# A change to a kernel

A Trainium2 kernel in raw Bass. Each change is traced through the code before it is run; then its result is given, and at the end why.

## The inputs

From the reference program:

~~~python
kernel_name = 'mk_adaln_ffn_d1_seqx_r2_bef02c'
_drawn_inputs = setup_inputs
def setup_inputs(seed: int=0):
    np.random.seed(seed)
    _w = jnp.asarray
    def _rec_inputs():
        import jax
        import jax.numpy as jnp
        _rk = jax.random.key(seed)
        x = -0.000125 + 0.9999 * jax.random.normal(jax.random.fold_in(_rk, 1), (8, 512, 2048), jnp.float32)
        _lenS = 512 - jax.random.randint(jax.random.fold_in(_rk, 7), (8,), 0, max(1, 512 // 4) + 1, jnp.int32)
        _lenS2 = 512 - jax.random.randint(jax.random.fold_in(_rk, 8), (8,), 0, max(1, 512 // 4) + 1, jnp.int32)
        itok_B_3_7 = jax.random.randint(jax.random.fold_in(_rk, 11), (8,), 3, 8, jnp.int32)
        return (x, itok_B_3_7)
    x, itok_B_3_7 = _rec_inputs()
    def _L0_cond_setup():
        import jax, jax.numpy as jnp
        import numpy as np
        RANK = 16
        ALPHA = 16.0
        SCALING = ALPHA / RANK
        N_ADAPTERS = 8
        IN_F = 2048
        OUT_F = 2048
        BATCH = 4
        SEQ = 1024
        key = jax.random.key(seed)
        kx, ka, kb, ki = jax.random.split(key, 4)
        x = jax.random.normal(kx, (BATCH, SEQ, IN_F), dtype=jnp.float32)
        A = jax.random.normal(ka, (N_ADAPTERS, OUT_F, RANK), dtype=jnp.float32) * 0.02
        B = jax.random.normal(kb, (N_ADAPTERS, RANK, IN_F), dtype=jnp.float32) * 0.02
        adapter_ids = jax.random.randint(ki, (BATCH,), 0, N_ADAPTERS, dtype=jnp.int32)
        return {'x': x, 'A': A, 'B': B, 'adapter_ids': adapter_ids}
    _L0_cond_all = _L0_cond_setup()
    _L0_cond_in = {k: v for k, v in _L0_cond_all.items() if k in ('A', 'B')}
    del _L0_cond_all
    def _L0_ffn_setup():
        import jax, jax.numpy as jnp
        import numpy as np
        TOP_K = 2
        SCALING = 32.0 / 64.0
        key = jax.random.key(seed)
        ks = jax.random.split(key, 6)
        Bsz, S, Din, Dout, R, E = (4, 1024, 2048, 2048, 64, 16)
        x = jax.random.normal(ks[0], (Bsz, S, Din), dtype=jnp.float32)
        base_w = jax.random.normal(ks[1], (Dout, Din), dtype=jnp.float32) * 0.02
        base_b = jax.random.normal(ks[2], (Dout,), dtype=jnp.float32) * 0.02
        A = jax.random.normal(ks[3], (R, Din), dtype=jnp.float32) * (1.0 / np.sqrt(Din))
        B = jax.random.normal(ks[4], (E, Dout, R), dtype=jnp.float32) * 0.02
        router_w = jax.random.normal(ks[5], (E, Din), dtype=jnp.float32) * 0.02
        return {'x': x, 'base_w': base_w, 'base_b': base_b, 'A': A, 'B': B, 'router_w': router_w}
    _L0_ffn_all = _L0_ffn_setup()
    _L0_ffn_in = {k: v for k, v in _L0_ffn_all.items() if k in ('base_w', 'base_b', 'A', 'B', 'router_w')}
    del _L0_ffn_all
    return {'x': x, 'itok_B_3_7': itok_B_3_7, 'L0_cond_A': _L0_cond_in['A'], 'L0_cond_B': _L0_cond_in['B'], 'L0_ffn_base_w': _L0_ffn_in['base_w'], 'L0_ffn_base_b': _L0_ffn_in['base_b'], 'L0_ffn_A': _L0_ffn_in['A'], 'L0_ffn_B': _L0_ffn_in['B'], 'L0_ffn_router_w': _L0_ffn_in['router_w']}
def setup_inputs(seed=0):
    import zlib
    import numpy as np
    out = dict(_drawn_inputs(seed))
    spreads = {}
    factors = {'L0_ffn_base_b': 2.768, 'L0_ffn_A': 8.0, 'L0_ffn_B': 8.0, 'L0_ffn_router_w': 8.0}
    for name, (base, spread) in spreads.items():
        noise = np.random.default_rng([zlib.crc32(name.encode()), seed]).standard_normal(out[name].shape)
        drawn = base * np.exp(spread * noise) if base else spread * noise
        out[name] = jnp.asarray(drawn.astype(out[name].dtype))
    for name, factor in factors.items():
        out[name] = (out[name] * factor).astype(out[name].dtype)
    return out
~~~

## The kernel

This version passes the check below. Parts that the changes do not touch are left out, as marked.

~~~python
from contextlib import ExitStack
import concourse.bass as bass
from concourse import mybir
F32 = mybir.dt.float32
F32R = mybir.dt.float32r
I32 = mybir.dt.int32
U32 = mybir.dt.uint32
ALU = mybir.AluOpType
ACT = mybir.ActivationFunctionType
AX = mybir.AxisListType
P = 128
BANK = 512
RING = 8
XRING = 8
def adaln_ffn(nc, x, itok, cond_A, cond_B, base_w, base_b, ffn_A, ffn_B, router_w, out):
    NB, T, D = x.shape
    NAD, _, RK = cond_A.shape
    E, O, R = ffn_B.shape
    NT = T // P
    NC = D // BANK
    KD = D // P
    KC = KD // NC
    OC = O // BANK
    EH = E // 2
    NP = E // 2
    MT = OC * NT
    assert T == BANK and NB * RK == P and NAD * RK == P and 2 * R == P and EH * RK == P and D == O
    W_GROUPS = O // (NT * P)
    PIECES = 2 * W_GROUPS
    NW = PIECES * KD
    TB_R, TB = 2 * RK, 3 * RK
    SQ = 32
    RS = (R + E + SQ - 1) // SQ
    NQ = P // SQ
    XD = D // NQ // 2
    BK = 2 * RK
    ET = BANK // P
    EG = 4
    GROUPS = E // EG * OC
    PER_C = E // EG
    WB = 4
    WN = BANK // 2
    x_v = x.rearrange("b (t p) d -> b p t d", p=P)
    out_v = out.rearrange("b (t p) d -> b p t d", p=P)
    w_q = base_w.rearrange("(g t l) (q d) -> g q l t d", t=WN // SQ, l=SQ, q=NQ)
    bexp_v = ffn_B.rearrange("(i a q) (c p t) r -> c q i p a (t r)", q=2, a=EG, c=OC, t=ET)
    condb_v = cond_B.rearrange("n k d -> (n k) d").rearrange("(t l) (q d) -> q l t d", l=SQ, q=NQ)
    ffna_v = ffn_A.rearrange("(t l) (q d) -> q l t d", l=SQ, q=NQ)
    x_0 = x[0].rearrange("(t l) (q d) -> q l t d", l=SQ, q=NQ)
    x_q = x.rearrange("b (t l) (q g d) -> b g q l t d", l=SQ, q=NQ, g=2)
    condA_q = cond_A.rearrange("n (q a l r) k -> n q l a (r k)", q=NQ, l=SQ, r=2)
    with ExitStack() as ctx:
        def sb(name, shape, dt=F32):
            return ctx.enter_context(nc.sbuf_tensor(name, shape, dt))
        def sem(name):
            return ctx.enter_context(nc.semaphore(name))
        def f32(ap):
            return ap.bitcast(F32)
        g_dram = nc.dram_tensor("g_hilo", (2, P, O), F32, kind="Internal").ap()
        xbuf = [sb(f"xbuf{q}", [P, NT, D]) for q in range(2)]
        xres = xbuf[1]
        xquad = xbuf[0][:, :, :].rearrange("p t d -> p (t d)").rearrange("p (g t d) -> p g t d", g=2, d=XD)
        bexpT = sb("bexpT", [P, OC, NP, BANK])
        with (nc.sbuf_tensor("early", [P, 2, RING, WN], F32) as early,
              nc.sbuf_tensor("early_u", [P, 2, 2, EG, ET * R], F32) as early_u):
            wT = early[:, 0, :, :]
            e_early = [early_u[:, q, l, :, :] for q, l in ((1, 0), (1, 1), (0, 1))]
            a_t = early[:, 1, :, :].rearrange("p l o -> p (l o)").rearrange("p (s m) -> p s m", s=KD)
        h_r = sb("h_r", [P, 2, 2, 2, BANK], F32R)
        u_r = sb("u_r", [P, 2, 2, 2, T], F32R)
        sbx_r = sb("sbx_r", [P, 2, T], F32R)
        gm_r = sb("gm_r", [P, O], F32R)
        xT = sb("xT", [P, XRING, T])
        bT = sb("bT", [P, KD, NB // 2, BK])
        table = sb("table", [P, NB, TB])
        cur = sb("cur", [P, 2, TB])
        tmp = sb("tmp", [P, 2, T])
# ... lines 78 to 80 left out
        spread = sb("spread", [P, 2, P])
        pick = sb("pick", [P, 2, RK])
        mask = sb("mask", [P, 2])
        iota_e = sb("iota_e", [P, E])
        tok = sb("tok", [1, NB], I32)
        mx = sb("mx", [P, NT])
        ex = sb("ex", [P, NT, E])
        ssum = sb("ssum", [P, NT])
        rs = sb("rs", [P, NT])
        top = sb("top", [P, NT, 8])
        sel = xT[:, 0, 0:NT * 2 * E].rearrange("p (t k e) -> p t k e", t=NT, k=2)
        comb = xT[:, 1, 0:NT * E].rearrange("p (t e) -> p t e", t=NT)
        wt2 = xT[:, 1, 128:128 + 2 * NT].rearrange("p (t k) -> p t k", t=NT)
        topf = xT[:, 1, 256:256 + 2 * NT].rearrange("p (t k) -> p t k", t=NT)
        topi = xT[:, 1, 384:384 + 8 * NT].bitcast(U32).rearrange("p (t k) -> p t k", t=NT)
        combk = xT[:, 2:4, :].rearrange("p a (t e k) -> p (a t) e k", e=E, k=RK)
        flat = bexpT[:, :, :, :].rearrange("p c a o -> p (c a o)")
        def carve(at, n):
            return flat[:, at:at + n]
        conda_q = carve(0, D).rearrange("p (n a f) -> p n a f", n=NAD, f=2 * RK)
        condb_q = carve(D, D).rearrange("p (t d) -> p t d", t=P // SQ)
        ffna_q = carve(2 * D, RS * BANK).rearrange("p (t d) -> p t d", t=RS)
        ffnaT = carve(3 * D, KD * RS * SQ).rearrange("p (s m) -> p s m", s=KD)
        xquad0 = carve(4 * D, 4 * D).rearrange("p (t d) -> p t d", d=BANK)
        e_in = e_early + [xT[:, XRING // 2:XRING // 2 + 2, :].rearrange("p a t -> p (a t)")
                          .rearrange("p (a m) -> p a m", a=EG)]
        w_in = [xbuf[b][:, :, :].rearrange("p t d -> p (t d)").rearrange("p (h t d) -> p h t d", h=2, d=BANK)[:, h]
                for b, h in ((1, 0), (1, 1), (0, 0), (0, 1))]
        bias_n = xT[:, XRING // 2:, :].rearrange("p a t -> p (a t)")
        bT_all = xT[:, 0:XRING // 2, :].rearrange("p a t -> p (a t)").rearrange("p (j n k) -> p j n k", n=NAD, k=RK)
        grT = tmp[0:E, :, :].rearrange("e a t -> e (a t)").rearrange("e (b g k) -> e b g k", b=NB, k=RK)
        g_out = [f32(u_r[:, 0, 0, :, :])] * (W_GROUPS - 1) + [tmp[:, :, :]]
        ps = ctx.enter_context(nc.psum_tensor("ps", [P, 8, BANK], F32))
        HB, ACC, MISC, BXB = 2, 4, 6, 7
        s_const, s_idn, s_masks, s_iota = sem("const"), sem("idn"), sem("masks"), sem("iota")
        s_tok, s_conda, s_condb, s_small, s_bias = sem("tok"), sem("conda"), sem("condb"), sem("small"), sem("bias")
        s_load = [[sem(f"w_loaded{k}_half{h}") for k in range(WB)] for h in range(2)]
        s_ein = [sem(f"expert_in{k}") for k in range(4)]
        s_ef, s_ec = sem("experts_flipped"), sem("experts_copied")
        s_store = [sem(f"store{c}") for c in range(OC)]
        s_xres = [sem(f"xres{c}") for c in range(NC)]
        s_x0 = [sem(f"x0_loaded_half{h}") for h in range(2)]
        s_xquad = [sem(f"xquad{g}") for g in range(2)]
        s_gst, s_gm = sem("g_stored"), [sem(f"gm{c}") for c in range(NC)]
        s_biashi, s_biaslo = sem("bias_hi"), sem("bias_lo")
        s_a = sem("a_copied")
        s_wt, s_wmm = sem("w_transposed"), sem("w_used")
        s_ghi, s_glo = sem("g_hi"), sem("g_lo")
        s_fat, s_bT, s_bsel = sem("ffna_transposed"), sem("b_transposed"), sem("b_selected")
        s_sm, s_grs, s_sel, s_table = sem("ga_gr"), sem("gr_copied"), sem("gr_spread"), sem("table_done")
        s_cur = sem("cur")
# ... lines 132 to 137 left out
        s_h, s_hhi, s_hlo = sem("h_done"), sem("h_hi"), sem("h_lo")
        s_acc, s_out = sem("tile_done"), sem("tile_added")
        s_dve, s_gate = sem("dve_chain"), sem("dve_gate")
        DVE_PER_FRONT = 17
        def need(eng, s, v):
            if v > 0:
                eng.wait_ge(s, v)
        class Batch:
            def __init__(self, n):
                self.n, self.half, self.q = n, n // 2, n % 2
        def batches(step):
            for n in range(NB):
                step(Batch(n), Batch(n + 1) if n + 1 < NB else None)
        def is_last(f):
            return f.n + 1 >= NB
        X_AT = {44 + 3 * j: j for j in range(KD)}
        BX_AFTER = {66: 4, 92: 8}
        SLOT_AT = {94: 8, 97: 9, 101: 10, 104: 11, 107: 12, 118: 13, 122: 14}
        SLOT_LAG = 4
        GA_AFTER, SEL_AFTER = 42, 48
        AT_AT, BT_AT, FA_AT, GA_AT, SEL_AT = 6, 24, 40, 46, 54
        H_AFTER = 122
        E_AT = {20: 0, 26: 1, 34: 2, 40: 3, 52: 4, 60: 5, 70: 6, 78: 7, 95: 8, 102: 9, 109: 10, 117: 11}
        E_LATE = {0: 12, 2: 13, 4: 14, 6: 15}
        E_SLOT = (0, 1, 2, 0, 1, 2, 0, 1, 2, 0, 1, 3, 0, 3, 1, 0)
        E_FRESH, EIN_AT = 11, 94
        PIECE_AT, X0_AT = {10: 4, 27: 5, 42: 6, 58: 7}, 26
        GHI_AT, GLO_AT = 34, 38
        XRES_AT, XQ_AT = 96, 110
        EB = 0
        def e_where(g):
            return g // PER_C, g // 2 % 2, g % 2
        def e_users(g):
            return [k for k in range(g) if E_SLOT[k] == E_SLOT[g]]
        def e_next(g):
            return [k for k in range(g + 1, GROUPS) if E_SLOT[k] == E_SLOT[g]][:1]
        def load_experts(eng, g, h):
            c, q, i = e_where(g)
            if e_users(g):
                eng.wait_ge(s_ef, e_users(g)[-1] + 1)
            elif g == E_FRESH:
                eng.wait_ge(s_bxq, KD)
            half = slice(h * (P // 2), (h + 1) * (P // 2))
            eng.dma_start(e_in[E_SLOT[g]][half], bexp_v[c, q, i, half]).then_inc(s_ein[E_SLOT[g]], 16)
        def load_small(eng, qs):
            for q in qs:
                eng.dma_start(ffna_q[q * SQ:(q + 1) * SQ, 0:R // SQ, :], ffna_v[q]).then_inc(s_small, 16)
                eng.dma_start(ffna_q[q * SQ:q * SQ + E, R // SQ, :], router_w[:, q * BANK:(q + 1) * BANK])\
                   .then_inc(s_small, 16)
        def load_cond_b(eng, qs):
            for q in qs:
                eng.dma_start(condb_q[q * SQ:(q + 1) * SQ], condb_v[q]).then_inc(s_condb, 16)
        T_AT = {m: (2 * m, 2 * m + 1) for m in range(8)}
        BX_BEFORE = {4: range(0, 8), 8: range(8, 16)}
        REFILL_AT = {4: 0, 8: 1}
        H_LO_AT = 1
        BXP_AT = 8
        SPREAD_AT, MAX_AT, EXP_AT, TOP_AT, COMB_AT, COMBK_AT = 9, 9, 9, 10, 11, 12
        CT_AT = UP_AT = {13: 0, 14: 1}
        def load_xquad(eng, b, g, qs):
            for q in qs:
                eng.dma_start(xquad[q * SQ:(q + 1) * SQ, g], x_q[b, g, q]).then_inc(s_xquad[g], 16)
        def load_x0(eng, qs):
            for q in qs:
                eng.dma_start(xquad0[q * SQ:(q + 1) * SQ], x_0[q]).then_inc(s_x0[q // 2], 16)
        def load_w(eng, n, qs):
            need(eng, s_wt, (n - WB + 1) * KD)
            for q in qs:
                eng.dma_start(w_in[n % WB][q * SQ:(q + 1) * SQ], w_q[n, q]).then_inc(s_load[q // 2][n % WB], 16)
        def load_xres(eng, b, c):
            eng.dma_start(xres[:, :, c * BANK:(c + 1) * BANK],
                          x_v[b, :, :, c * BANK:(c + 1) * BANK]).then_inc(s_xres[c], 16)
        def xquad_free(eng, f, g):
            eng.wait_ge(s_xe, f.n * KD + (g + 1) * KD // 2)
        def load_cond_a(eng, ns):
            for n in ns:
                for q in range(NQ):
                    eng.dma_start(conda_q[q * SQ:(q + 1) * SQ, n, :, :], condA_q[n, q]).then_inc(s_conda, 16)
        def adapter(eng, b):
            return eng.value_load(tok[0:1, b:b + 1], min_val=0, max_val=NAD - 1)
        block = ctx.enter_context(nc.Block())
        @block.sync
        def _(sp):
            def store_g(g):
                sp.wait_ge(s_glo, g + 1)
                sp.dma_start(g_dram[:, :, g * BANK:(g + 1) * BANK].rearrange("l p o -> p l o"),
                             g_out[g]).then_inc(s_gst, 16)
            def load_gm(b, c):
                for rep in range(2):
                    for l in range(2):
                        row = (2 * rep + l) * RK
                        sp.dma_start(f32(gm_r[row:row + RK, c * BANK:(c + 1) * BANK]),
                                     g_dram[l, b * RK:(b + 1) * RK, c * BANK:(c + 1) * BANK]).then_inc(s_gm[c], 16)
            load_w(sp, 0, (0, 1))
            load_cond_a(sp, range(0, NAD // 2))
            for row in (64, 96):
                sp.dma_start(bias_n[row:row + 1, :], base_b.rearrange("(a o) -> a o", a=1)).then_inc(s_bias, 16)
            load_w(sp, 1, (0, 1))
            load_cond_b(sp, (0, 1))
            load_w(sp, 2, (0, 1))
            sp.wait_ge(s_const, 1)
            load_small(sp, (0, 1))
            load_experts(sp, 0, 0)
            load_w(sp, 3, (0, 1))
            load_experts(sp, 1, 0)
            load_experts(sp, 2, 0)
            load_w(sp, 4, (0, 1))
            load_experts(sp, 3, 0)
            load_experts(sp, 4, 0)
            load_x0(sp, (0, 1))
            load_w(sp, 5, (0, 1))
            load_experts(sp, 5, 0)
            load_experts(sp, 6, 0)
            store_g(0)
            load_w(sp, 6, (0, 1))
            load_experts(sp, 7, 0)
            load_w(sp, 7, (0, 1))
            load_experts(sp, 8, 0)
            load_experts(sp, 9, 0)
            store_g(1)
            load_experts(sp, 10, 0)
            sp.wait_ge(s_gst, 32)
            for c in range(2):
                load_gm(0, c)
            sp.wait_ge(s_wt, 6 * KD)
            for c in range(0, OC, 2):
                load_xres(sp, 0, c)
            load_experts(sp, 11, 0)
            store_g(2)
            load_experts(sp, 12, 0)
            sp.wait_ge(s_wt, 7 * KD)
            load_xquad(sp, 1, 0, (0, 1))
            sp.wait_ge(s_gst, 48)
            load_gm(0, 2)
            load_experts(sp, 13, 0)
            load_experts(sp, 14, 0)
            sp.wait_ge(s_wt, 8 * KD)
            load_xquad(sp, 1, 1, (0, 1))
            store_g(3)
            sp.wait_ge(s_gst, 64)
            load_gm(0, 3)
            load_experts(sp, 15, 0)
            def step(b, f):
                for c in range(OC):
                    if f is None and c == OC - 1:
                        for t in range(NT):
                            sp.wait_ge(s_out, b.n * MT + NT * c + t + 1)
                            sp.dma_start(out_v[b.n, :, t, c * BANK:(c + 1) * BANK],
                                         xres[:, t, c * BANK:(c + 1) * BANK]).then_inc(s_store[c], 16)
                        continue
                    if f is not None and c < 2 and not is_last(f):
                        xquad_free(sp, f, c)
                        load_xquad(sp, f.n + 1, c, range(0, NQ // 2))
                    sp.wait_ge(s_out, b.n * MT + NT * (c + 1))
                    sp.dma_start(out_v[b.n, :, :, c * BANK:(c + 1) * BANK],
                                 xres[:, :, c * BANK:(c + 1) * BANK]).then_inc(s_store[c], 16)
                    if f is None:
                        continue
                    load_gm(f.n, c)
                    if c > 0:
                        reload(b, f, c - 1)
                if f is not None:
                    reload(b, f, OC - 1)
            def reload(b, f, c):
                sp.wait_ge(s_store[c], b.n * 16 + 16)
                load_xres(sp, f.n, c)
            batches(step)
            for c in range(OC):
                sp.wait_ge(s_store[c], 16 * NB + (16 * (NT - 1) if c == OC - 1 else 0))
        @block.gpsimd
        def _(pool):
            pool.memset(ffna_q[:, R // SQ, :], 0.0).then_inc(s_const, 1)
            pool.wait_ge(s_const, 1)
            pool.memset(ident[:, :], 0.0).then_inc(s_idn, 1)
            pool.wait_ge(s_idn, 1)
            pool.affine_select(out=ident[:, :], in_=ident[:, :], compare_op=ALU.not_equal, fill=1.0, base=0,
                               pattern=[[-1, P]], channel_multiplier=1).then_inc(s_idn, 1)
            fills = [(f32(gm_r[64:P, :]), 0.0), (table[:, :, :], 0.0), (f32(sbx_r[64:P, :, :]), 1.0)]
            pool.wait_ge(s_idn, 2)
            for n, (where, value) in enumerate(fills):
                pool.memset(where, value).then_inc(s_const, 1)
                pool.wait_ge(s_const, n + 2)
            pool.iota(iota_e[:, :], [[1, E]], base=0, channel_multiplier=0,
                      allow_small_or_imprecise_dtypes=True).then_inc(s_iota, 1)
            pool.wait_ge(s_iota, 1)
            pool.wait_ge(s_tok, 16)
            ids = [adapter(pool, b) for b in range(NB)]
            pool.wait_ge(s_bias, 32)
            for n, row in enumerate((64, 96)):
                pool.tensor_copy(gm_r[row:row + 1, :], bias_n[row:row + 1, :]).then_inc(s_biashi, 1)
                pool.wait_ge(s_biashi, n + 1)
            pool.tensor_tensor(gm_r[96:97, :], bias_n[96:97, :], f32(gm_r[96:97, :]), ALU.subtract)\
                .then_inc(s_biaslo, 1)
            pool.wait_ge(s_bT, KC)
            pool.wait_ge(s_biaslo, 1)
            for b in range(NB):
                pool.tensor_copy(bT[:, :, b // 2, b % 2 * RK:(b % 2 + 1) * RK],
                                 bT_all[:, :, bass.ds(ids[b], 1), :].rearrange("p j n k -> p j (n k)"))\
                    .then_inc(s_bsel, 1)
            def front(f):
                pool.wait_ge(s_table, 4)
                need(pool, s_h, (f.n - 1) * 2 * OC)
                need(pool, s_lg, f.n - 1)
                pool.tensor_copy(cur[:, f.q, :], table[:, f.n, :]).then_inc(s_cur, 1)
# ... lines 342 to 346 left out
                if f.n == 0:
                    pool.wait_ge(s_ef, E_FRESH)
                for h in range(2):
                    pool.wait_ge(s_uhi, f.n * 2 + h + 1)
                    pool.tensor_tensor(u_r[:, f.q, 1, h, :], tmp[:, h, :], f32(u_r[:, f.q, 0, h, :]),
                                       ALU.subtract).then_inc(s_ulo, 1)
            pool.wait_ge(s_biaslo, 1)
            front(Batch(0))
            def step(b, f):
                if f is not None:
                    front(f)
            batches(step)
        @block.scalar
        def _(act):
            def copy(dst, src):
                return act.activation(dst, src, ACT.Copy)
            act.dma_start(tok[:, :], itok.rearrange("(a b) -> a b", a=1)).then_inc(s_tok, 16)
            load_w(act, 0, (2, 3))
            load_cond_a(act, range(NAD // 2, NAD))
            load_w(act, 1, (2, 3))
            load_cond_b(act, (2, 3))
            load_w(act, 2, (2, 3))
            act.wait_ge(s_const, 1)
            load_small(act, (2, 3))
            load_experts(act, 0, 1)
            load_w(act, 3, (2, 3))
            load_experts(act, 1, 1)
            load_experts(act, 2, 1)
            act.wait_ge(s_idn, 2)
            act.activation(mx[:, 0:1], ident[:, 0:1], ACT.Copy)
            def copy_experts(g):
                act.wait_ge(s_ef, g + 1)
                for k in e_next(g):
                    load_experts(act, k, 1)
                for at, there, count in ((0, s_a, NB), (0, s_bT, KC), (1, s_fat, 2), (1, s_sm, 1),
                                         (2, s_xe, KD)):
                    if g == PER_C * at:
                        act.wait_ge(there, count)
                c, q, i = e_where(g)
                src = ps[:, EB:EB + 2, :].rearrange("p b o -> p (b o)")\
                    .rearrange("p (a h m) -> p a m h", a=EG, h=2)
                dst = bexpT[q * R:(q + 1) * R, c, i * EG:(i + 1) * EG, :].rearrange("r a (m h l) -> r l a m h", h=2, l=2)
                for l in range(2):
                    ins = copy(dst[:, l], src[l * R:(l + 1) * R])
                ins.then_inc(s_ec, 1)
            def g_hi(g):
                act.wait_ge(s_wmm, (g + 1) * 2 * KD)
                need(act, s_gst, 16 * g)
                if g == W_GROUPS - 1:
                    act.wait_ge(s_ulo, 2)
                copy(g_out[g][:, 0, :].bitcast(F32R), ps[:, ACC + g % 2, :]).then_inc(s_ghi, 1)
            def h_hi(b, c):
                for h in range(2):
                    act.wait_ge(s_h, (b.n * OC + c) * 2 + h + 1)
                    if h == 0:
                        need(act, s_acc, (b.n * OC + c - 1) * NT)
                    copy(h_r[:, c % 2, 0, h, :], ps[:, HB + h, :]).then_inc(s_hhi, 1)
            def slot(f, m, refill=True):
                if refill and m in REFILL_AT and not is_last(f):
                    xquad_free(act, f, REFILL_AT[m])
                    load_xquad(act, f.n + 1, REFILL_AT[m], range(NQ // 2, NQ))
                if m == BXP_AT:
                    act.wait_ge(s_bxq, f.n * KD + KD)
# ... lines 410 to 424 left out
                if m == COMBK_AT:
                    act.wait_ge(s_comb, f.n + 1)
                    for a in range(2):
                        copy(combk[:, 2 * a:2 * a + 2].rearrange("p t e k -> p (t e) k"),
                             comb[:, 2 * a:2 * a + 2].rearrange("p t e -> p (t e)").unsqueeze(2)
                             .to_broadcast([P, 2 * E, RK])).then_inc(s_combk, 1)
                if m in UP_AT:
                    h = UP_AT[m]
# ... lines 433 to 437 left out
            for n in range(NW):
                if n in PIECE_AT:
                    load_w(act, PIECE_AT[n], (2, 3))
                if n == X0_AT:
                    load_x0(act, (2, 3))
                if n == EIN_AT:
                    load_experts(act, E_FRESH, 1)
                if n == XRES_AT:
                    act.wait_ge(s_wt, 6 * KD)
                    for c in range(1, OC, 2):
                        load_xres(act, 0, c)
                if n == XQ_AT:
                    act.wait_ge(s_wt, 7 * KD)
                    load_xquad(act, 1, 0, (2, 3))
                if n >= GHI_AT and n % (2 * KD) == GHI_AT % (2 * KD):
                    g_hi(n // (2 * KD) - 1)
                if n in E_AT:
                    copy_experts(E_AT[n])
                if n in SLOT_AT:
                    if SLOT_AT[n] in UP_AT:
                        act.wait_ge(s_gst, 16 * (W_GROUPS - 1))
                    slot(first, SLOT_AT[n], False)
            g_hi(W_GROUPS - 1)
            act.wait_ge(s_wmm, NW)
            h_hi(first, 0)
            act.wait_ge(s_wt, NW)
            load_xquad(act, 1, 1, (2, 3))
            def step(b, f):
                for c in range(OC):
                    for t in range(NT):
                        if t == H_LO_AT:
                            if c < OC - 1:
                                h_hi(b, c + 1)
                            elif f is not None:
                                h_hi(f, 0)
                        if b.n == 0 and c * NT + t in E_LATE:
                            copy_experts(E_LATE[c * NT + t])
                        if f is not None:
                            slot(f, c * NT + t)
            batches(step)
        @block.vector
        def _(dve):
            dve.wait_ge(s_idn, 2)
            dve.tensor_reduce(pick[:, :, :].rearrange("p q k -> p (q k)"),
                              ident[:, :].rearrange("p (g c) -> p c g", c=2 * RK), AX.X, ALU.add)\
               .then_inc(s_masks, 1)
            dve.wait_ge(s_masks, 1)
            dve.tensor_reduce(mask[:, :], pick[:, :, :], AX.X, ALU.add).then_inc(s_masks, 1)
            for q in range(2):
                dve.tensor_copy(spread[:, q, :].rearrange("p (g k) -> p g k", k=RK),
                                pick[:, q, :].unsqueeze(1).to_broadcast([P, P // RK, RK])).then_inc(s_masks, 1)
            dve.wait_ge(s_tok, 16)
            ids = [adapter(dve, b) for b in range(NB)]
            def take_a():
                dve.wait_ge(s_conda, 16 * NAD * NQ)
                for b in range(NB):
                    dve.tensor_copy(a_t[:, :, b * RK:(b + 1) * RK].rearrange("p (a r) k -> p a r k", r=2),
                                    conda_q[:, bass.ds(ids[b], 1), :, :]
                                    .rearrange("p n a (r k) -> p (n a) r k", r=2)).then_inc(s_a, 1)
            def ffna_transposes():
                dve.wait_ge(s_small, 2 * NQ * 16)
                by_r = ffna_q.rearrange("p t (a l r) -> p r a t l", l=SQ, r=2)
                to_r = ffnaT.rearrange("p (a r) (t l) -> p r a t l", r=2, l=SQ)
                for r in range(2):
                    dve.transpose(to_r[:, r], by_r[:, r]).then_inc(s_fat, 1)
            def w_transpose(n):
                g, s = n // KD, n % KD
                if s == 0:
                    for half in range(2):
                        dve.wait_ge(s_load[half][g % WB], (g // WB + 1) * NQ // 2 * 16)
                need(dve, s_wmm, n - RING + 1)
                if n == 0:
                    dve.wait_ge(s_const, 1)
                src = w_in[g % WB].rearrange("p t (a l r) -> p a r t l", l=SQ, r=2)[:, s // 2, s % 2]
                dve.transpose(wT[:, n % RING, :].rearrange("p (t l) -> p t l", l=SQ), src).then_inc(s_wt, 1)
            def b_transposes():
                dve.wait_ge(s_condb, 16 * NQ)
                for i in range(KC):
                    dve.transpose(bT_all[:, 4 * i:4 * i + 4, :, :].rearrange("p j n k -> p j (n k)")
                                  .rearrange("p j (t l) -> p j t l", l=SQ),
                                  condb_q[:, :, i * P:(i + 1) * P].rearrange("p t (j l) -> p j t l", l=SQ))\
                       .then_inc(s_bT, 1)
            def take_ga():
                dve.wait_ge(s_const, 3)
                dve.wait_ge(s_sm, 1)
                ga = ps[:, MISC, 0:P].rearrange("p (b k) -> p b k", b=NB)
                for n in range(2):
                    dve.tensor_scalar(table[n * R:(n + 1) * R, :, n * RK:(n + 1) * RK],
                                      ga[0:R], 0.5, None, ALU.mult).then_inc(s_table, 1)
                dve.tensor_copy(grT, ps[R:R + E, MISC, 0:P].rearrange("p (b k) -> p b k", b=NB).unsqueeze(2)
                                .to_broadcast([E, NB, P // RK, RK])).then_inc(s_grs, 1)
            def take_sel():
                dve.wait_ge(s_sel, 1)
                by_q = ps[:, MISC, P:P + NB * E].rearrange("p (h q e) -> p q h e", q=2, e=E)
                to_q = table[:, :, TB_R:TB_R + E].rearrange("p (h q) e -> p q h e", q=2)
                for q in range(2):
                    dve.tensor_scalar(to_q[:, q], by_q[:, q], mask[:, q:q + 1], None, ALU.mult)\
                       .then_inc(s_table, 1)
            def g_lo(g):
                dve.wait_ge(s_ghi, g + 1)
                dve.tensor_tensor(g_out[g][:, 1, :].bitcast(F32R), ps[:, ACC + g % 2, :], g_out[g][:, 0, :],
                                  ALU.subtract).then_inc(s_glo, 1)
            def h_lo(b, c):
                for h in range(2):
                    dve.wait_ge(s_hhi, (b.n * OC + c) * 2 + h + 1)
                    dve.tensor_tensor(h_r[:, c % 2, 1, h, :], ps[:, HB + h, :], f32(h_r[:, c % 2, 0, h, :]),
                                      ALU.subtract).then_inc(s_hlo, 1)
            def x_transpose(f, j):
                g, i = j // (KD // 2), j % (KD // 2)
                if f.n == 0:
                    src = xquad0[:, :, j * SQ:(j + 1) * SQ]
                    if j == 0:
                        for half in range(2):
                            dve.wait_ge(s_x0[half], NQ // 2 * 16)
                else:
                    src = xquad[:, g, :, i * SQ:(i + 1) * SQ]
                    if i == 0:
                        dve.wait_ge(s_xquad[g], f.n * NQ * 16)
                if j == 0:
                    need(dve, s_ct, f.n * 2)
                if f.n == 1 and j == XRING // 2:
                    dve.wait_ge(s_ef, max(g for g in range(GROUPS) if E_SLOT[g] == E_SLOT[E_FRESH]) + 1)
                need(dve, s_bxq, f.n * KD + j - XRING + 1)
                dve.transpose(xT[:, j % XRING, :].rearrange("p (t l) -> p t l", l=SQ), src).then_inc(s_xe, 1)
            def slot(f, m, x_too=True):
                base = f.n * DVE_PER_FRONT
                at = {MAX_AT: 0, TOP_AT: 1, COMB_AT: 10}.get(m, 0)
                count = [at]
                def link(ins):
                    count[0] += 1
                    return ins.then_inc(s_dve, 1)
                def after(n=None):
                    dve.wait_ge(s_dve, base + (count[0] if n is None else n))
                def wide(ap):
                    return ap.unsqueeze(2).to_broadcast([P, NT, E])
# ... lines 573 to 621 left out
            for n in range(NW):
# ... lines 623 to 631 left out
                if n == SEL_AT:
                    take_sel()
                if n in X_AT:
                    j = X_AT[n]
                    if j == 0:
                        dve.wait_ge(s_bsel, NB)
                    if j == XRING // 2:
                        dve.wait_ge(s_biaslo, 1)
                    x_transpose(first, j)
                if n >= GLO_AT and n % (2 * KD) == GLO_AT % (2 * KD):
                    g_lo(n // (2 * KD) - 1)
                if n - SLOT_LAG in SLOT_AT:
                    slot(first, SLOT_AT[n - SLOT_LAG], False)
            g_lo(W_GROUPS - 1)
            h_lo(first, 0)
            def step(b, f):
                for c in range(OC):
                    for t in range(NT):
                        m = c * NT + t
                        if t == H_LO_AT:
                            if c < OC - 1:
                                h_lo(b, c + 1)
                            elif f is not None:
                                h_lo(f, 0)
                        if f is not None and m == MT - 1:
                            slot(f, m)
                        dve.wait_ge(s_acc, b.n * MT + m + 1)
                        if t == 0:
                            dve.wait_ge(s_xres[c], b.n * 16 + 16)
                        xs = xres[:, t, c * BANK:(c + 1) * BANK]
                        dve.tensor_tensor(xs, ps[:, ACC + t % 2, :], xs, ALU.add).then_inc(s_out, 1)
                        if f is not None and m < MT - 1:
                            slot(f, m)
            batches(step)
        @block.tensor
        def _(pe):
            pe.wait_ge(s_idn, 2)
            def flip(bank, at, src, n=P):
                return pe.transpose(ps[:, bank, at:at + n], src, ident[0:n, 0:n])
            def w_product(n):
                g, s = n // KD, n % KD
                if n == 0:
                    pe.wait_ge(s_a, NB)
                if s == 0:
                    need(pe, s_glo, g // 2 - 1)
                pe.wait_ge(s_wt, n + 1)
                pe.matmul(ps[:, ACC + g // 2 % 2, g % 2 * WN:(g % 2 + 1) * WN], a_t[:, s, :], wT[:, n % RING, :],
                          start=(s == 0), stop=(s == KD - 1)).then_inc(s_wmm, 1)
            def expert_flips(g):
                pe.wait_ge(s_ein[E_SLOT[g]], 32 * (len(e_users(g)) + 1))
                need(pe, s_ec, g)
                for k in range(2 * EG):
                    ins = flip(EB + k // 4, k % 4 * P, e_in[E_SLOT[g]][:, k // 2, k % 2 * P:(k % 2 + 1) * P])
                ins.then_inc(s_ef, 1)
            def ga_products():
                pe.wait_ge(s_fat, 2)
                for s in range(KD):
                    ins = pe.matmul(ps[0:R + E, MISC, 0:P], ffnaT[:, s, 0:R + E], a_t[:, s, :], start=(s == 0),
                                    stop=(s == KD - 1))
                ins.then_inc(s_sm, 1)
            def sel_products():
                pe.wait_ge(s_grs, 1)
                for b in range(NB):
                    ins = pe.matmul(ps[:, MISC, P + b * E:P + (b + 1) * E], grT[:, b].rearrange("e g k -> e (g k)"),
                                    ident[0:E, 0:E], start=True, stop=True)
                ins.then_inc(s_sel, 1)
            def h_products(b, c):
                pe.wait_ge(s_cur, b.n + 1)
                if b.n == 0:
                    pe.wait_ge(s_ec, PER_C * (c + 1))
                for h in range(2):
                    need(pe, s_hlo, (b.n * OC + c - 1) * 2 + h + 1)
                    for j in range(4):
                        ins = pe.matmul(ps[32 * j:32 * j + 32, HB + h, :], cur[:, b.q, 0:2 * RK],
                                        bexpT[:, c, 4 * h + j, :], start=True, stop=True)
                    ins.then_inc(s_h, 1)
            def tile_products(b, c, t):
# ... lines 709 to 713 left out
                if t == 0:
                    pe.wait_ge(s_gm[c], b.n * 64 + 64)
                    pe.wait_ge(s_hlo, (b.n * OC + c) * 2 + 2)
                need(pe, s_out, b.n * MT + m - 1)
                tok_t = slice(t * P, (t + 1) * P)
                for h in range(2):
                    hi, lo = h_r[:, c % 2, 0, h, :], h_r[:, c % 2, 1, h, :]
# ... lines 721 to 725 left out
            def bx_products(f, m):
                for j in BX_BEFORE.get(m, ()):
                    if j == 0:
                        need(pe, s_up, f.n * 2)
                        pe.wait_ge(s_bsel, NB)
                    pe.wait_ge(s_xe, f.n * KD + j + 1)
                    at = j % NQ * SQ
                    pe.matmul(ps[at:at + BK, BXB, :], bT[:, j, f.half, :], xT[:, j % XRING, :],
                              start=(j < NQ), stop=(j >= KD - NQ)).then_inc(s_bxq, 1)
            def slot(f, m):
                if m == SPREAD_AT:
# ... lines 737 to 755 left out
            for n in range(NW):
                if n in E_AT:
                    expert_flips(E_AT[n])
                w_product(n)
# ... lines 760 to 770 left out
            def step(b, f):
                for c in range(OC):
                    if c < OC - 1:
                        h_products(b, c + 1)
                    elif f is not None:
                        h_products(f, 0)
                    if f is not None:
                        bx_products(f, c * NT)
                    for t in range(NT):
                        tile_products(b, c, t)
                        if b.n == 0 and c * NT + t in E_LATE:
                            expert_flips(E_LATE[c * NT + t])
                        if f is not None:
                            slot(f, c * NT + t)
            batches(step)
_INS = ["x", "itok_B_3_7", "L0_cond_A", "L0_cond_B", "L0_ffn_base_w", "L0_ffn_base_b", "L0_ffn_A", "L0_ffn_B",
        "L0_ffn_router_w"]
def kernel(**inputs):
# ... lines 789 to 793 left out
    for name in _INS:
        a = np.ascontiguousarray(inputs[name])
        arrays[f"in_{name}"] = a
        args.append(nc.dram_tensor(f"in_{name}", a.shape, mybir.dt.from_np(a.dtype), kind="ExternalInput").ap())
    shape = inputs["x"].shape
    args.append(nc.dram_tensor("out_0", shape, F32, kind="ExternalOutput").ap())
# ... lines 800 to 803 left out
~~~

## The check

Each version is built for the chip and then run in the instruction-level simulator with its race detector on. The run must end, and the outputs must be finite and agree with the reference within bounds. A version can fail by a data race, a semaphore race, a deadlock, NaN or inf, wrong values, a read of memory that it has not written, or a refusal by the build. The simulator fills memory that was never written with NaN and refuses most reads of bytes that still belong to an earlier tile.

## Change 1, to the kernel above

~~~diff
--- before.py
+++ after.py
@@ -48,7 +48,7 @@
     ffna_v = ffn_A.rearrange("(t l) (q d) -> q l t d", l=SQ, q=NQ)
     x_0 = x[0].rearrange("(t l) (q d) -> q l t d", l=SQ, q=NQ)
     x_q = x.rearrange("b (t l) (q g d) -> b g q l t d", l=SQ, q=NQ, g=2)
-    condA_q = cond_A.rearrange("n (q a l r) k -> n q l a (r k)", q=NQ, l=SQ, r=2)
+    condA_q = cond_A.rearrange("n (p r) k -> p n (r k)", p=P)
     with ExitStack() as ctx:
         def sb(name, shape, dt=F32):
             return ctx.enter_context(nc.sbuf_tensor(name, shape, dt))
@@ -97,7 +97,7 @@
         flat = bexpT[:, :, :, :].rearrange("p c a o -> p (c a o)")
         def carve(at, n):
             return flat[:, at:at + n]
-        conda_q = carve(0, D).rearrange("p (n a f) -> p n a f", n=NAD, f=2 * RK)
+        conda_q = carve(0, D).rearrange("p (n f) -> p n f", n=NAD)
         condb_q = carve(D, D).rearrange("p (t d) -> p t d", t=P // SQ)
         ffna_q = carve(2 * D, RS * BANK).rearrange("p (t d) -> p t d", t=RS)
         ffnaT = carve(3 * D, KD * RS * SQ).rearrange("p (s m) -> p s m", s=KD)
@@ -150,18 +150,18 @@
                 step(Batch(n), Batch(n + 1) if n + 1 < NB else None)
         def is_last(f):
             return f.n + 1 >= NB
-        X_AT = {44 + 3 * j: j for j in range(KD)}
-        BX_AFTER = {66: 4, 92: 8}
-        SLOT_AT = {94: 8, 97: 9, 101: 10, 104: 11, 107: 12, 118: 13, 122: 14}
+        X_AT = {82 + 3 * j // 2: j for j in range(KD)}
+        BX_AFTER = {90: 4, 101: 8}
+        SLOT_AT = {103: 8, 106: 9, 109: 10, 112: 11, 115: 12, 120: 13, 124: 14}
         SLOT_LAG = 4
         GA_AFTER, SEL_AFTER = 42, 48
         AT_AT, BT_AT, FA_AT, GA_AT, SEL_AT = 6, 24, 40, 46, 54
         H_AFTER = 122
-        E_AT = {20: 0, 26: 1, 34: 2, 40: 3, 52: 4, 60: 5, 70: 6, 78: 7, 95: 8, 102: 9, 109: 10, 117: 11}
-        E_LATE = {0: 12, 2: 13, 4: 14, 6: 15}
+        E_AT = {30: 0, 50: 1, 62: 2, 74: 3, 82: 4, 88: 5, 92: 6, 97: 7, 102: 8, 107: 9, 112: 10, 118: 11}
+        E_LATE = {1: 12, 2: 13, 5: 14, 6: 15}
         E_SLOT = (0, 1, 2, 0, 1, 2, 0, 1, 2, 0, 1, 3, 0, 3, 1, 0)
-        E_FRESH, EIN_AT = 11, 94
-        PIECE_AT, X0_AT = {10: 4, 27: 5, 42: 6, 58: 7}, 26
+        E_FRESH, EIN_AT = 11, 103
+        PIECE_AT, X0_AT = {26: 5, 51: 6, 63: 7}, 31
         GHI_AT, GLO_AT = 34, 38
         XRES_AT, XQ_AT = 96, 110
         EB = 0
@@ -209,10 +209,9 @@
                           x_v[b, :, :, c * BANK:(c + 1) * BANK]).then_inc(s_xres[c], 16)
         def xquad_free(eng, f, g):
             eng.wait_ge(s_xe, f.n * KD + (g + 1) * KD // 2)
-        def load_cond_a(eng, ns):
-            for n in ns:
-                for q in range(NQ):
-                    eng.dma_start(conda_q[q * SQ:(q + 1) * SQ, n, :, :], condA_q[n, q]).then_inc(s_conda, 16)
+        def load_cond_a(eng, h):
+            half = slice(h * (P // 2), (h + 1) * (P // 2))
+            eng.dma_start(conda_q[half], condA_q[half]).then_inc(s_conda, 16)
         def adapter(eng, b):
             return eng.value_load(tok[0:1, b:b + 1], min_val=0, max_val=NAD - 1)
         block = ctx.enter_context(nc.Block())
@@ -229,7 +228,7 @@
                         sp.dma_start(f32(gm_r[row:row + RK, c * BANK:(c + 1) * BANK]),
                                      g_dram[l, b * RK:(b + 1) * RK, c * BANK:(c + 1) * BANK]).then_inc(s_gm[c], 16)
             load_w(sp, 0, (0, 1))
-            load_cond_a(sp, range(0, NAD // 2))
+            load_cond_a(sp, 0)
             for row in (64, 96):
                 sp.dma_start(bias_n[row:row + 1, :], base_b.rearrange("(a o) -> a o", a=1)).then_inc(s_bias, 16)
             load_w(sp, 1, (0, 1))
@@ -240,28 +239,27 @@
             load_experts(sp, 0, 0)
             load_w(sp, 3, (0, 1))
             load_experts(sp, 1, 0)
+            load_w(sp, 4, (0, 1))
             load_experts(sp, 2, 0)
-            load_w(sp, 4, (0, 1))
+            load_w(sp, 5, (0, 1))
             load_experts(sp, 3, 0)
+            load_x0(sp, (0, 1))
             load_experts(sp, 4, 0)
-            load_x0(sp, (0, 1))
-            load_w(sp, 5, (0, 1))
+            load_w(sp, 6, (0, 1))
+            store_g(0)
             load_experts(sp, 5, 0)
-            load_experts(sp, 6, 0)
-            store_g(0)
-            load_w(sp, 6, (0, 1))
-            load_experts(sp, 7, 0)
             load_w(sp, 7, (0, 1))
-            load_experts(sp, 8, 0)
+            store_g(1)
+            for g in range(6, 9):
+                load_experts(sp, g, 0)
+            sp.wait_ge(s_wt, 6 * KD)
+            for c in range(0, OC, 2):
+                load_xres(sp, 0, c)
             load_experts(sp, 9, 0)
-            store_g(1)
-            load_experts(sp, 10, 0)
             sp.wait_ge(s_gst, 32)
             for c in range(2):
                 load_gm(0, c)
-            sp.wait_ge(s_wt, 6 * KD)
-            for c in range(0, OC, 2):
-                load_xres(sp, 0, c)
+            load_experts(sp, 10, 0)
             load_experts(sp, 11, 0)
             store_g(2)
             load_experts(sp, 12, 0)
@@ -322,6 +320,7 @@
             pool.wait_ge(s_iota, 1)
             pool.wait_ge(s_tok, 16)
             ids = [adapter(pool, b) for b in range(NB)]
+            pool.wait_ge(s_a, NB)
             pool.wait_ge(s_bias, 32)
             for n, row in enumerate((64, 96)):
                 pool.tensor_copy(gm_r[row:row + 1, :], bias_n[row:row + 1, :]).then_inc(s_biashi, 1)
@@ -362,7 +361,7 @@
                 return act.activation(dst, src, ACT.Copy)
             act.dma_start(tok[:, :], itok.rearrange("(a b) -> a b", a=1)).then_inc(s_tok, 16)
             load_w(act, 0, (2, 3))
-            load_cond_a(act, range(NAD // 2, NAD))
+            load_cond_a(act, 1)
             load_w(act, 1, (2, 3))
             load_cond_b(act, (2, 3))
             load_w(act, 2, (2, 3))
@@ -371,6 +370,7 @@
             load_experts(act, 0, 1)
             load_w(act, 3, (2, 3))
             load_experts(act, 1, 1)
+            load_w(act, 4, (2, 3))
             load_experts(act, 2, 1)
             act.wait_ge(s_idn, 2)
             act.activation(mx[:, 0:1], ident[:, 0:1], ACT.Copy)
@@ -489,17 +489,18 @@
             dve.wait_ge(s_tok, 16)
             ids = [adapter(dve, b) for b in range(NB)]
             def take_a():
-                dve.wait_ge(s_conda, 16 * NAD * NQ)
+                dve.wait_ge(s_conda, 32)
                 for b in range(NB):
-                    dve.tensor_copy(a_t[:, :, b * RK:(b + 1) * RK].rearrange("p (a r) k -> p a r k", r=2),
-                                    conda_q[:, bass.ds(ids[b], 1), :, :]
-                                    .rearrange("p n a (r k) -> p (n a) r k", r=2)).then_inc(s_a, 1)
+                    dve.tensor_copy(a_t[:, :, b * RK:(b + 1) * RK],
+                                    conda_q[:, bass.ds(ids[b], 1), :].rearrange("p n (r k) -> p (n r) k", k=RK))\
+                       .then_inc(s_a, 1)
             def ffna_transposes():
                 dve.wait_ge(s_small, 2 * NQ * 16)
-                by_r = ffna_q.rearrange("p t (a l r) -> p r a t l", l=SQ, r=2)
-                to_r = ffnaT.rearrange("p (a r) (t l) -> p r a t l", r=2, l=SQ)
-                for r in range(2):
-                    dve.transpose(to_r[:, r], by_r[:, r]).then_inc(s_fat, 1)
+                by_r = ffna_q.rearrange("p t (l r) -> p r t l", l=SQ)
+                to_r = ffnaT.rearrange("p r (t l) -> p r t l", l=SQ)
+                for h in range(2):
+                    part = slice(h * KD // 2, (h + 1) * KD // 2)
+                    dve.transpose(to_r[:, part], by_r[:, part]).then_inc(s_fat, 1)
             def w_transpose(n):
                 g, s = n // KD, n % KD
                 if s == 0:
@@ -508,7 +509,7 @@
                 need(dve, s_wmm, n - RING + 1)
                 if n == 0:
                     dve.wait_ge(s_const, 1)
-                src = w_in[g % WB].rearrange("p t (a l r) -> p a r t l", l=SQ, r=2)[:, s // 2, s % 2]
+                src = w_in[g % WB].rearrange("p t (l r) -> p r t l", l=SQ)[:, s]
                 dve.transpose(wT[:, n % RING, :].rearrange("p (t l) -> p t l", l=SQ), src).then_inc(s_wt, 1)
             def b_transposes():
                 dve.wait_ge(s_condb, 16 * NQ)
~~~

### Trace

1. The diff, in order.
 - `condA_q` becomes `"n (p r) k -> p n (r k)"`, and `conda_q` becomes a 3-D view of the same carve.
 - Schedule tables: `X_AT`, `BX_AFTER`, `SLOT_AT`, `E_AT`, `E_LATE`, `EIN_AT`, `PIECE_AT` and `X0_AT` change. `SLOT_LAG`, `GHI_AT`, `GLO_AT` and `H_AFTER` stay.
 - `load_cond_a` becomes one DMA per half (s_conda).
 - The SP order of `load_w`, `load_experts`, `load_x0`, `store_g` and `load_xres` changes.
 - Pool gains `wait_ge(s_a, NB)`.
 - ACT issues piece 4 in its prologue.
 - `take_a`, `ffna_transposes` and `w_transpose` use a new order of the contraction index.

 Constants: KD=16, NW=128, OC=NT=4, W_GROUPS=4, GROUPS=16, PER_C=4, RING=XRING=8.

2. Contraction order. In the new layout, partition p and slot r of cond_A hold d = 16p + r. With p = 32q + l this is d = 512q + 16l + r. In `w_in`, quadrant q holds columns 512q to 512q+511, and `"p t (l r) -> p r t l"` picks 16l + s. After the 32x32 block transposes, partition 32q + l of slot s holds d = 512q + 16l + s. `ffna_q` uses the same `(l r)`. All three operands agree, so the sums only change order.

3. Shapes. `conda_q` is [128, 8, 256] and fills 2048 words. One adapter, `p (n r) k`, is [128, 16, 16], which matches `a_t[:, :, b*16:(b+1)*16]`. The `ffna` halves are 0:8 and 8:16, each [128, 8, 3, 32], and s_fat still reaches 2. The two cond_A DMAs add 16 each, and `wait_ge(s_conda, 32)` is their full total. The Trainium skill's DMA page says only a full increment means landed data, and this wait takes it.

4. Pool's new wait: can it close a cycle? `take_a` needs s_conda and the token load. Before its new wait, Pool has already given s_const, s_idn and s_iota. It then supplies s_biaslo and s_bsel. Among the printed waits, DVE first needs s_bsel at X_AT j=0 (n=82) and s_biaslo at j=4 (n=88). The line calling `take_a` is left out, but AT_AT is 6 and `w_product(0)` waits `s_a`, so `take_a` precedes those. No cycle here.

5. Weight pieces. Piece 4 needs s_wt 16, and DVE reaches n=15 with s_wmm 8, for which PE needs no ACT work. Pieces 5, 6, 7 on ACT at 26, 51, 63 need s_wt 32, 48, 64. DVE needs those pieces at 80, 96 and 112, so each comes in time. On SP, w5 precedes e3; w6 follows e4, whose wait is s_ef 2 (PE n=50); w7 follows e5 (s_ef 3, PE n=62). No piece waits for work that itself needs that piece.

6. Expert loads and stores. A few trips:
 - e3 waits s_ef 1 (PE 30) and is flipped at 74.
 - e7 waits s_ef 5 (PE 82) and is flipped at 97.
 - e10 waits s_ef 8 (PE 97) and is flipped at 112.
 - e11 waits s_bxq 16 (PE 101) and is flipped at 118.
 - `store_g(0)` needs s_glo 1 (DVE 38), and ACT wants s_gst 16 at n=66. In front of it stand e4 and w6, both met by PE 50 and DVE 47.
 - `store_g(1)` needs s_glo 2 (DVE 70), before ACT 98.

 `flips(g)` needs s_ec g. In `E_AT` each copy stands at its flip's n, before the next flip. The late ones at m=1, 2, 5, 6 finish before `h_products(0,3)` asks for s_ec 16 at the start of c=2.

7. X transposes. `82 + 3*j//2` gives 82, 83, 85, 86, 88, ..., 103, 104, sixteen distinct keys. PE after n=90 needs s_xe 8, given at DVE n=92, where `w_transpose(92)` needs s_wmm 85; PE has 91. After 101, s_xe 16 comes at DVE n=104, which needs s_wmm 97; PE has 102. Between them, `g_lo(2)` at DVE 102 needs ACT `g_hi(2)` at 98, and that needs s_wmm 96 and s_gst 32. ACT `copy_experts(8)` at 102 waits s_xe 16, and DVE then has its s_ghi. The ring moves. Region c=2 of `bexpT` aliases `xquad0`; that same wait protects it.

8. Slots, per engine. ACT runs `slot(first, SLOT_AT[n], False)` at n itself: 103, 106, 109, 112, 115, 120, 124. DVE runs `if n - SLOT_LAG in SLOT_AT`, so at 107, 110, 113, 116, 119, 124 and 128. The printed loop on DVE is `for n in range(NW)`, which ends at n=127. Before the change the last key was 122, giving 126, which was inside.
 Does another printed line make that call? After the loop come `g_lo(W_GROUPS - 1)`, `h_lo(first, 0)` and `step`, and `step` calls slots only for f = batch 1 and later. So DVE never runs slot 14 of the first batch.

9. Does DVE have work in slot 14? Part of its `slot` is left out, so its text cannot be quoted. The printed facts narrow it. `CT_AT = UP_AT = {13: 0, 14: 1}` gives slot 14 the second half h=1 of the u computation. The value u is kept in `tmp[:, h, :]`: Pool subtracts `u_r[:, f.q, 0, h, :]` from it. Its h=1 half is formed from the transposed gates in the BXB bank (`need(pe, s_up, f.n * 2)` before PE overwrites BXB, two s_up per batch) and `bx` in SBUF. Combining two tensors elementwise, one of them from PSUM, is not for GpSimd, which the Trainium skill's PSUM page says cannot touch PSUM. ACTIVATE computes func(scale·in + bias), with scale and bias immediates or [128,1] operands, so it does not multiply two full tensors. PE writes only PSUM. DVE is the engine left for the product into `tmp`, so slot 14 very likely holds its h=1 half.

10. Consequence. With that half missing, s_up stops at 1 for the first batch. ACT's slot 14 at n=124 would then wait for the missing half, so its second s_uhi never comes. Pool stands at `pool.wait_ge(s_uhi, f.n * 2 + h + 1)` with value 2 and does not give s_ulo 2. ACT's `g_hi(3)` also demands `act.wait_ge(s_ulo, 2)`, so s_ghi 4 is not given. DVE stands at `g_lo(3)` on `wait_ge(s_ghi, 4)` and so cannot reach batch 1's slots, which might have raised the counts. SP's `store_g(3)` stands on s_glo 4. Every engine waits.

11. Remaining ACT order near the end. XQ at 110 waits s_wt 112 (DVE 111). DVE slot 9 at 110 precedes it and feeds ACT slot 9 at 106, so nothing crosses. ACT slot 12 at 115 waits s_comb, expected from DVE slot 11 at 116, which needs s_wmm 109. These positions hold; only key 124 falls outside the loop.

12. Weighing. The layout change, the loads and the rings hold in the lines shown. The lost DVE call follows on every schedule from 124 + 4 = 128 and `range(128)`. Its effect rests on the unseen body of DVE's slot, where the printed uses of `tmp` and s_up point to work for h=1. The forecast is a hang in the first front. If that body turned out empty at m=14, the version would be expected to pass, with the riskiest access, the reuse of `xquad0`'s part of `bexpT`, closed by the `s_xe, KD` wait.

Verdict before the run: it deadlocks (chance of passing: 10 in 100).

### Result

The version deadlocked.

~~~text
DeadlockException: Deadlock detected!
simulate(): machine quiescent with 11 timeline(s) still parked — deadlock:
  Core 0: ACT waits for DVE, DVE waits for ACT.
  Core 0: ACT is stuck at I-810 (Activation, kernel.py:361): u_product (Sem166) is 1 and must be >= 2. DVE I-1781 (TensorTensor, kernel.py:621) would add 1, but comes 73 instructions after I-1654, where DVE is stuck; 13 more instructions would add to it.
  Core 0: DVE is stuck at I-1654 (TensorTensor, kernel.py:539): g_hi (Sem145) is 3 and must be >= 4. ACT I-814 (Activation, kernel.py:361) would add 1, but comes 2 instructions after I-810, where ACT is stuck.
  Core 0: PL is stuck at I-594 (TensorTensor, kernel.py:350): u_hi (Sem167) is 1 and must be >= 2. ACT I-810 (Activation, kernel.py:361) would add 1, but ACT is stuck at it; 14 more instructions would add to it.
  Core 0: PE is stuck at I-3091 (EventSemaphore, just before kernel.py:706): g_lo (Sem146) is 3 and must be >= 4. DVE I-1654 (TensorTensor, kernel.py:539) would add 1, but DVE is stuck at it.
  Core 0: SP is stuck at I-141 (DMACop
~~~

## Trying a fix

Steps 8 to 10 found it: key 124 plus `SLOT_LAG` is 128, outside `range(NW)`. The message matches: u_product is 1 for ACT's 2, and g_hi is 3 for DVE's 4. The cut SP line adds nothing. With `SLOT_LAG` at 4, a call inside the loop needs a last key of at most 123; 122 was the passing version's.

~~~diff
--- before.py
+++ after.py
@@ -153,5 +153,5 @@
         X_AT = {82 + 3 * j // 2: j for j in range(KD)}
         BX_AFTER = {90: 4, 101: 8}
-        SLOT_AT = {103: 8, 106: 9, 109: 10, 112: 11, 115: 12, 120: 13, 124: 14}
+        SLOT_AT = {103: 8, 106: 9, 109: 10, 112: 11, 115: 12, 120: 13, 122: 14}
         SLOT_LAG = 4
         GA_AFTER, SEL_AFTER = 42, 48
~~~

DVE now reaches slot 14 at n=126, where `w_transpose` needs only s_wmm 119, and PE needs no later expert copy from ACT to get there. The second product then frees ACT, Pool and `g_lo(3)`. Slots 13 and 14 stand two steps apart, closer than before, and the left-out PE slot lines could mind that. The late expert flips have not yet run and could hide a second fault, though their printed counts agree. Chance of passing: 88 in 100.

The patched version passed the check.

The pass confirms that every engine finishes with slot 14 called by DVE at 126, and that the late expert flips hide no second fault in the simulator; the patched version was not run on a chip. The patch cures the fault: the missing instructions are issued again, with no wait added. It gives up two steps of the retiming, for slot 14 alone, on each engine that reads `SLOT_AT`.

## Why change 1 failed

The rule is the code's own arithmetic: a slot that DVE runs `SLOT_LAG` steps late is issued only if its key plus the lag lies inside `range(NW)`. Before the change the last key, 122, gave 126, and nothing printed checks the sum. The instructions are missing from the program itself, so the waits on them would hang a chip too (not run).

The trace in hindsight. The trace's forecast of a hang in the first front was right. Steps 8 and 10 decided it: the lagged call falls outside the loop, and the waits of ACT, DVE and Pool close as described.

Step 6 holds: `E_LATE` puts groups 12 to 15 at m=1, 2, 5 and 6, all before c=2, and the patched version ran through them.

Step 9 rested on the left-out body of DVE's slot and inferred that h=1 is formed there; the message settles it, since a DVE TensorTensor is what adds to `u_product`. The try's forecast asked whether slots 13 and 14, two steps apart, would disturb PE's left-out slot lines; the pass shows that they do not in this check.

To carry over. When a schedule table is retimed and one engine reads it with a lag, add the lag to the largest key and check that the sum still lies inside that engine's loop.
